# A change to a kernel

A Trainium2 kernel in Tile. Each change is traced through the code before it is run; then its result is given, and at the end why.

## The inputs

From the reference program:

~~~python
kernel_name = 'mk_recurrent_d2_jaxref_r8_1f1211'
~~~

The reference program's inputs, by name, type and shape:

~~~text
L0_attn_x: float32 [16, 256, 128]
L0_attn_Wq: float32 [128, 1024]
L0_attn_Wk: float32 [128, 1024]
L0_attn_Wv: float32 [128, 1024]
L0_attn_Wo: float32 [1024, 128]
L0_attn_bo: float32 [128]
L0_ffn_router_DE: float32 [128, 8]
L0_ffn_w1_eDF: float32 [8, 128, 352]
L0_ffn_w3_eDF: float32 [8, 128, 352]
L0_ffn_w2_eFD: float32 [8, 352, 128]
L0_ffn_ws1_DF: float32 [128, 352]
L0_ffn_ws3_DF: float32 [128, 352]
L0_ffn_ws2_FD: float32 [352, 128]
L1_attn_Wq: float32 [128, 128]
L1_attn_bq: float32 [128]
L1_attn_Wk: float32 [128, 128]
L1_attn_bk: float32 [128]
L1_attn_Wv: float32 [128, 128]
L1_attn_bv: float32 [128]
L1_attn_Wo: float32 [128, 128]
L1_attn_bo: float32 [128]
L1_ffn_wqkv: float32 [2, 128, 1536]
L1_ffn_q_scale: float32 [2, 64]
L1_ffn_k_scale: float32 [2, 64]
L1_ffn_wo: float32 [2, 512, 128]
L1_ffn_ln_g: float32 [2, 128]
L1_ffn_ln_b: float32 [2, 128]
L1_ffn_w1: float32 [2, 128, 682]
L1_ffn_b1: float32 [2, 682]
L1_ffn_w2: float32 [2, 341, 128]
L1_ffn_b2: float32 [2, 128]
~~~

## The kernel

This version passes the check below. Parts that the changes do not touch are left out, as marked.

~~~python
from contextlib import ExitStack
import numpy as np
import concourse.bass as bass
import concourse.tile as tile
from concourse import mybir
from concourse.bass import ds
from concourse.masks import make_identity
from concourse._compat import with_exitstack
F32 = mybir.dt.float32
F32R = mybir.dt.float32r
BF16 = mybir.dt.bfloat16
I32 = mybir.dt.int32
AF = mybir.ActivationFunctionType
ALU = mybir.AluOpType
AX = mybir.AxisListType
PSUM = bass.MemoryType.PSUM
DRAM = bass.MemoryType.DRAM
P = 128
NB = 16
NT = 32
NG = 8
E = 8
F = 352
NBLK = 39
NSH = 3
NPRE = 8
NSE = 5
NEG = -1.0e9
NEGW = -1.0e25
FCH = ((0, 128), (128, 128), (256, 96))
HID = 341
HCH = ((0, 128), (128, 128), (256, 85))
@with_exitstack
def recurrent_kernel(ctx: ExitStack, tc: tile.TileContext, a: dict):
    nc = tc.nc
    mm = nc.tensor.matmul
    V, S, G, SY = nc.vector, nc.scalar, nc.gpsimd, nc.sync
    def mm3(out, ah, al, bh, bl):
        mm(out, ah, bh, start=True, stop=False)
        mm(out, ah, bl, start=False, stop=False)
        mm(out, al, bh, start=False, stop=True)
    def split(hi, lo, src, eng=None):
        if eng is G:
            G.tensor_copy(hi, src)
        else:
            S.copy(hi, src)
        V.tensor_tensor(lo, src, hi.bitcast(F32), ALU.subtract)
    const = ctx.enter_context(tc.tile_pool(name="const", bufs=1))
    big = ctx.enter_context(tc.tile_pool(name="big", bufs=1))
    ps = ctx.enter_context(tc.tile_pool(name="ps", bufs=2, space=PSUM))
    NBANK = {"s": 2, "t": 2, "j": 2, "o": 1, "e": 1}
    third = iter(range(1, 1 << 20))
    def bank(tag, name, shape=(P, 512)):
        if tag == "d":
            tag = "e" if next(third) % 3 == 0 else "j"
        return ps.tile(list(shape), F32, tag=tag, name=name, bufs=NBANK[tag])
    X = big.tile([P, NT, P], F32, name="X")
    Y = big.tile([P, NT, P], F32, name="Y")
    Z = big.tile([P, NT, P], F32, name="Z")
    def rows(t, g):
        return t[:, 4 * g : 4 * g + 4, :]
    def dram_rows(ap, g):
        return ap.rearrange("b (t p) d -> p (b t) d", p=P)[:, 4 * g : 4 * g + 4, :]
    for g in range(NG):
        SY.dma_start(rows(X, g), dram_rows(a["x"], g))
    ident = const.tile([P, P], F32, name="ident")
    make_identity(nc, ident)
    mhalf = const.tile([P, 4], F32, name="mhalf")
    G.memset(mhalf, -0.5)
    ones = const.tile([P, P], F32, name="ones")
    G.memset(ones, 1.0)
    identb = const.tile([P, P], BF16, name="identb")
    V.tensor_copy(identb, ident)
    mW = const.tile([P, 2, 2, P], BF16, name="mW")
    G.memset(mW, 0.0)
    for n, t, off in ((128, 0, 0), (64, 1, 64)):
        m_ = mW[:n, 0, t, :]
        G.affine_select(m_, m_, pattern=[[-1, 128]], compare_op=ALU.is_ge, fill=NEGW, base=off, channel_multiplier=1)
        G.affine_select(m_, m_, pattern=[[1, 128]], compare_op=ALU.is_ge, fill=NEGW, base=64 - off,
                        channel_multiplier=-1)
    V.tensor_copy(mW[64:128, 0, 1, :], mW[64:128, 0, 0, :])
    V.tensor_copy(mW[:, 1, :, :], mW[:, 0, :, :])
    tri = const.tile([P, P], F32, name="tri")
    G.affine_select(tri, ones, pattern=[[1, 128]], compare_op=ALU.is_ge, fill=0.0, base=0,
                    channel_multiplier=-1)
    def bcast_row(name, src, n, pool=const):
        t = pool.tile([P, n], F32, name=name)
        SY.dma_start(t, src.partition_broadcast(P))
        return t
    def after(ins, first):
        if first is not None:
            tc.add_manual_dep(ins.ins, first.ins.name,
                              mybir.DependencyInfo(mybir.DependencyClass.NoSync, mybir.DependencyReason.DATA),
                              reason="order")
    def layer_norm(pool, src, dst, n, tag, first=None):
        st = pool.tile([P, n, 6], F32, tag=tag + "st", name=tag + "st")
        mv = pool.tile([P, n, 2], F32, tag=tag + "mv", name=tag + "mv")
        rs = pool.tile([P, n], F32, tag=tag + "rs", name=tag + "rs")
        for t in range(n):
            after(V.bn_stats(st[:, t, :], src[:, t, :]), first)
            V.bn_aggr(mv[:, t, :], st[:, t, :])
        V.tensor_scalar(rs, mv[:, :, 1], 1e-5, None, ALU.add)
        G.tensor_tensor(rs, rs, mhalf[:, :n], ALU.pow)
        for t in range(n):
            V.tensor_scalar(dst[:, t, :], src[:, t, :], mv[:, t, 0:1], rs[:, t : t + 1],
                            ALU.subtract, ALU.mult)
    def silu_mul(ex, n, w, out, u1, u3):
        S.activation(ex[:n, :w], u1, AF.Silu)
        V.tensor_tensor(out, ex[:n, :w], u3, ALU.mult)
    def causal_head(wk, qks, b, vv, oP, base, b0, vt, hc):
        pS = bank("s", "pS")
        r = slice(base, base + 64)
        q0, qh, ql, k0, kh, kl, stack = qks
        mm(pS[:, 0:128], q0[r, b, :], k0[r, b, :], start=True, stop=True)
        if stack is None:
            mm3(pS[:, 128:384], qh[r, b, :], ql[r, b, :], kh[r, b0 : b0 + 256], kl[r, b0 : b0 + 256])
        else:
            qs, ks = stack
            mm(pS[:, 128:384], ql[r, b, :], kh[r, b0 : b0 + 256], start=True, stop=False)
            mm(pS[:, 128:384], qs[:, base // 64, b, :], ks[:, base // 64, b0 : b0 + 256], start=False, stop=True)
        Pt = wk.tile([P, 384], F32, tag="Pt", name="Pt", bufs=6)
        nm = wk.tile([P, 2], F32, tag="nm", name="nm", bufs=6)
        su = wk.tile([P, 2], F32, tag="su", name="su", bufs=6)
        parts = (slice(0, 128), slice(128, 384))
        for i, c in enumerate(parts):
            V.tensor_tensor_reduce(out=Pt[:, c], in0=pS[:, c], in1=mC[:, c], op0=ALU.add, op1=ALU.min,
                                   scale=-1.0, scalar=3.0e38, accum_out=nm[:, i : i + 1])
            S.activation(Pt[:, c], Pt[:, c], AF.Exp, bias=nm[:, i : i + 1], scale=-1.0, accum_out=su[:, i : i + 1])
        V.reciprocal(su, su)
        for i, c in enumerate(parts):
            G.tensor_scalar(Pt[:, c], Pt[:, c], su[:, i : i + 1], 1.0, ALU.mult, ALU.mult)
        pT = bank("t", "pT")
        nc.tensor.transpose(pT[:, 0:128], Pt[:, 0:128], ident)
        nc.tensor.transpose(pT[:, 128:256], Pt[:, 128:256], ident)
        nc.tensor.transpose(pT[:, 256:384], Pt[:, 256:384], ident)
        tT = wk.tile([P, 384], F32, tag="tT", name="tT", bufs=4)
        S.copy(tT, pT[:, 0:384])
        mm(oP[r, b0 : b0 + 256], vv[:, vt, hc : hc + 64], tT[:, 0:256], start=True, stop=False, skip_group_check=True)
        mm(oP[r, b0 + 128 : b0 + 256], vv[:, vt + 1, hc : hc + 64], tT[:, 256:384], start=False, stop=True,
           skip_group_check=True)
    reds = {}
    def window_heads(wk, qT, kT, vv, vs, oP, base, hc, rq, key):
        pS = bank("s", "pS")
        r = slice(base, base + 64)
        mm(pS, identb, mW.rearrange("p a b c -> p (a b c)"), start=True, stop=False, skip_group_check=True)
        for i in range(2):
            q, k = qT[r, i, :], kT[r, i, :]
            c = 256 * i
            mm(pS[:, c : c + 128], q[:, 0:128], k[:, 0:128], start=False, stop=True, skip_group_check=True)
            mm(pS[0:64, c + 128 : c + 256], q[:, 128:192], k[:, 64:192], start=False, stop=True, skip_group_check=True)
            mm(pS[64:128, c + 128 : c + 256], q[:, 192:256], k[:, 128:256], start=False, stop=True, skip_group_check=True)
        Pt = wk.tile([P, 512], F32, tag="Pt", name="Pt", bufs=4)
        nm = wk.tile([P, 2, 2], F32, tag="nm", name="nm", bufs=6)
        su = wk.tile([P, 4], F32, tag="su", name="su", bufs=6)
        reds[key] = V.tensor_reduce(nm, pS.rearrange("p (i t n) -> p i t n", i=2, t=2), AX.X, ALU.max)
        V.scalar_tensor_tensor(nm, nm, -1.0, rq, ALU.mult, ALU.mult)
        for i in range(4):
            c = slice(128 * i, 128 * i + 128)
            S.activation(Pt[:, c], pS[:, c], AF.Exp, bias=nm[:, i // 2, i % 2 : i % 2 + 1],
                         scale=rq[:, i // 2, i % 2 : i % 2 + 1], accum_out=su[:, i : i + 1])
        V.reciprocal(su, su)
        for i in range(4):
            c = slice(128 * i, 128 * i + 128)
            G.tensor_scalar(Pt[:, c], Pt[:, c], su[:, i : i + 1], 1.0, ALU.mult, ALU.mult)
        pT = bank("t", "pT")
        for i in range(4):
            nc.tensor.transpose(pT[:, 128 * i : 128 * i + 128], Pt[:, 128 * i : 128 * i + 128], ident)
        tT = wk.tile([P, 2, 256], F32, tag="tT", name="tT", bufs=2)
        S.copy(tT, pT.rearrange("p (i n) -> p i n", i=2))
        for i in range(2):
            h = slice(hc + 128 * i, hc + 128 * i + 64)
            mm(oP[r, i, 0:128], vv[:, 0, h], tT[:, i, 0:128], start=True, stop=True)
            mm(oP[r, i, 128:192], vs[:, h], tT[:, i, 128:192], start=True, stop=True)
            mm(oP[r, i, 192:256], vv[:, 1, h], tT[:, i, 192:256], start=True, stop=True)
    def weave(main, side, n):
        for _ in main:
            for _ in range(n):
                next(side, None)
        for _ in side:
            pass
    l0 = ctx.enter_context(ExitStack())
    xp = l0.enter_context(tc.tile_pool(name="xnT", bufs=1))
    xq = l0.enter_context(ExitStack())
    x0 = xq.enter_context(tc.tile_pool(name="xnT0", bufs=1))
    dr = ctx.enter_context(tc.tile_pool(name="dram", bufs=1, space=DRAM))
    xT = [[p_.tile([P, NT * P // 2], F32R, name=f"xT{i}{n}") for n in "hl"] for i, p_ in enumerate((x0, xp))]
    def xcols(g, t=None):
        o = 512 * (g % 4) + (0 if t is None else t * P)
        return [w[:, o : o + (512 if t is None else P)] for w in xT[g // 4]]
    wsh = xp.tile([P, 2, F], F32R, name="wsh")
    wsl = xp.tile([P, 2, F], F32R, name="wsl")
    ws2 = xp.tile([P, 3, P], F32, name="ws2")
    posi = const.tile([P, NT], I32, name="posi")
    bei = xp.tile([P, NBLK], I32, name="bei")
    rt = xp.tile([P, 2, E], F32R, name="rt")
    xb = dr.tile([NBLK * P, P], F32, name="xb")
    yb = dr.tile([NBLK * P, P], F32, name="yb")
    xs = dr.tile([NB, P, 2, 256], F32, name="xs")
    wdp = l0.enter_context(ExitStack())
    wd = wdp.enter_context(tc.tile_pool(name="wD", bufs=1))
    cw = wdp.enter_context(tc.tile_pool(name="awork", bufs=2))
    dwp = l0.enter_context(ExitStack())
    dw = dwp.enter_context(tc.tile_pool(name="dwork", bufs=2))
    csx = dwp.enter_context(ExitStack())
    cs = csx.enter_context(tc.tile_pool(name="asmall", bufs=1))
    mC = wd.tile([P, 384], F32, name="mC")
# ... lines 207 to 210 left out
    wv = wd.tile([P, 2, 1024], F32R, tag="wv", name="wv")
    wqk = [wd.tile([P, 2, 2, 512], F32R, tag=f"wqk{h}", name=f"wqk{h}") for h in range(2)]
    def attn_weights(h):
        for i, n in enumerate("qkv"):
            w = cw.tile([P, 512], F32, tag="wstg", name="wst2", bufs=3)
            S.dma_start(w, a[f"L0_attn_W{n}"][:, h * 512 : h * 512 + 512])
            p = [wqk[h][:, i, k, :] if i < 2 else wv[:, k, h * 512 : h * 512 + 512] for k in range(2)]
            split(*p, w)
    def norm_group(g):
        layer_norm(cw, rows(X, g), rows(Z, g), 4, "ln")
        tp = bank("t", "tp")
        for t in range(4):
            nc.tensor.transpose(tp[:, t * P : t * P + P], Z[:, 4 * g + t, :], ident)
        split(*xcols(g), tp)
    norm_group(0)
    attn_weights(0)
    norm_group(1)
    attn_weights(1)
    woh = dw.tile([P, 8, P], F32R, name="woh", bufs=1)
    wol = dw.tile([P, 8, P], F32R, name="wol", bufs=1)
    boD = bcast_row("boD", a["L0_attn_bo"], P, wd)
    for h in range(2):
        w = cw.tile([P, 4, P], F32, tag="wstg", name="wst2", bufs=3)
        SY.dma_start(w, a["L0_attn_Wo"].rearrange("(c p) d -> p c d", p=P)[:, 4 * h : 4 * h + 4, :])
        S.mul(woh[:, 4 * h : 4 * h + 4, :], w, 0.5)
        V.scalar_tensor_tensor(wol[:, 4 * h : 4 * h + 4, :], w, 0.5, woh[:, 4 * h : 4 * h + 4, :].bitcast(F32),
                               ALU.mult, ALU.subtract)
    V.tensor_scalar(boD, boD, 0.5, None, ALU.mult)
    rtr = cs.tile([P, E], F32, name="rtr")
    SY.dma_start(rtr, a["L0_ffn_router_DE"])
    ws13 = cs.tile([P, 2, F], F32, tag="ws13", name="ws13")
    SY.dma_start(ws13[:, 0, :], a["L0_ffn_ws1_DF"])
    SY.dma_start(ws13[:, 1, :], a["L0_ffn_ws3_DF"])
    for c, (o, n) in enumerate(FCH):
        SY.dma_start(ws2[:n, c, :], a["L0_ffn_ws2_FD"][o : o + n, :])
    zr = cs.tile([P, P], F32, name="zr")
    G.memset(zr, 0.0)
    S.dma_start(xb.rearrange("(k p) d -> p k d", p=P),
                zr.rearrange("p (o d) -> p o d", o=1).to_broadcast([P, NBLK, P]))
    vbuf, qk, oTs, pas = {}, {}, {}, {}
    ds2 = None
    DQ = DK = SY
    def d_front(g, hp):
        xh, xl = xcols(g)
        if hp % 2 == 0:
            vv = vbuf[g, hp // 2] = dw.tile([P, 4, 256], F32, tag="vv", name="vv", bufs=3)
            wc_ = slice(128 * hp, 128 * hp + 256)
            for t in range(0, 4, 2):
                pv = bank("d", "pv", (P, 2, 256))
                for i in range(2):
                    mm3(pv[:, i, :], *xcols(g, t + i), wv[:, 0, wc_], wv[:, 1, wc_])
                V.tensor_copy(vv[:, t : t + 2, :], pv)
                yield
        wq, wk = ([wqk[hp // 4][:, i, k, 128 * (hp % 4) : 128 * (hp % 4) + 128] for k in range(2)] for i in range(2))
        q0 = dw.tile([P, 2, P], F32, tag="q0", name="q0")
        qh = dw.tile([P, 2, P], F32R, tag="qh", name="qh")
        ql = dw.tile([P, 2, P], F32R, tag="ql", name="ql")
        pq = bank("d", "pq", (P, 2, 2, P))
        mm3(pq.rearrange("p b t d -> p (b t d)"), *wq, xh, xl)
        S.mul(q0, pq[:, :, 0, :], 0.125)
        S.mul(qh, pq[:, :, 1, :], 0.125)
        V.scalar_tensor_tensor(ql, pq[:, :, 1, :], 0.125, qh.bitcast(F32), ALU.mult, ALU.subtract)
        yield
        k0 = dw.tile([P, 2, P], F32, tag="k0", name="k0")
        kh = dw.tile([P, 512], F32R, tag="kh", name="kh")
        kl = dw.tile([P, 512], F32R, tag="kl", name="kl")
        pk = bank("d", "pk")
        mm3(pk, *wk, xh, xl)
        V.tensor_copy(kh, pk)
        V.tensor_copy(k0, pk.rearrange("p (b t) -> p b t", b=2)[:, :, 0:128])
        V.tensor_tensor(kl, pk, kh.bitcast(F32), ALU.subtract)
        stack = None
        if ds2 is not None:
            qs = ds2.tile([P, 2, 2, P], F32R, tag="qs", name="qs")
            ks = ds2.tile([P, 2, 512], F32R, tag="ks", name="ks")
            lo, hi = slice(0, 64), slice(64, 128)
            for h, own, far in ((0, lo, hi), (1, hi, lo)):
                DQ.dma_start(qs[own, h].bitcast(F32), qh[own].bitcast(F32))
                DQ.dma_start(qs[far, h].bitcast(F32), qh[own].bitcast(F32))
                DK.dma_start(ks[own, h].bitcast(F32), kh[own].bitcast(F32))
                DK.dma_start(ks[far, h].bitcast(F32), kl[own].bitcast(F32))
            stack = (qs, ks)
        qk[g, hp] = (q0, qh, ql, k0, kh, kl, stack)
        yield
    def d_heads(g, hp):
        if hp % 4 == 0:
            oTs[g] = (dw.tile([P, 4, 512], F32R, tag="oTh", name="oTh", bufs=1),
                      dw.tile([P, 4, 512], F32R, tag="oTl", name="oTl", bufs=1))
        qks = qk.pop((g, hp))
        vv = vbuf[g, hp // 2]
        oP = bank("o", "oP")
        for b in range(2):
            for h in range(2):
                causal_head(dw, qks, b, vv, oP, 64 * h, 256 * b, 2 * b, (hp % 2) * 128 + 64 * h)
                yield
        oh, ol = oTs[g]
        split(oh[:, hp % 4, :], ol[:, hp % 4, :], oP)
        if hp % 4 == 3:
            po = bank("o", "po")
            for c in range(4):
                w = slice(hp - 3 + c, hp - 2 + c)
                wh, wl = (t[:, w, :].rearrange("p o d -> p (o d)") for t in (woh, wol))
                mm(po, wh, oh[:, c, :], start=c == 0, stop=False)
                mm(po, wh, ol[:, c, :], start=False, stop=False)
                mm(po, wl, oh[:, c, :], start=False, stop=c == 3)
            pa = cw.tile([P, 512], F32, tag="wstg", name="pa", bufs=3)
            if hp == 3:
                S.copy(pa, po)
                pas[g] = pa
            else:
                V.tensor_tensor(pa, po, pas.pop(g), ALU.add)
                tp = bank("t", "tpo")
                for t in range(4):
                    nc.tensor.transpose(tp[:, t * P : t * P + P], pa[:, t * P : t * P + P], ident)
                V.tensor_tensor(rows(Y, g), tp.rearrange("p (t d) -> p t d", t=4),
                                boD.unsqueeze(1).to_broadcast([P, 4, P]), ALU.add)
    def chain(*gens):
        for g_ in gens:
            yield from g_
    units = [(g, hp) for g in range(NG) for hp in range(8)]
    def d_units(lo, hi, more=iter(()), last=False):
        if lo == 0:
            for _ in d_front(*units[0]):
                pass
        for i in range(lo, hi):
            side = d_front(*units[i + 1]) if i + 1 < len(units) else iter(())
            for _ in d_heads(*units[i]):
                next(side, None)
                next(side, None)
                next(more, None)
            for _ in side:
                pass
        if last:
            for _ in more:
                pass
    d_units(0, 2)
    for g in range(2, NG):
        norm_group(g)
    split(rt[:, 0, :], rt[:, 1, :], rtr)
    split(wsh, wsl, ws13)
    sc = cs.tile([P, NT, E], F32, name="sc")
    def scores():
        for g in range(NG):
            psc = bank("d", "psc", (P, 4, 2, E))
            for t in range(4):
                xh, xl = xcols(g, t)
                mm(psc[:, t], xh, rt, start=True, stop=False)
                mm(psc[:, t], xl, rt, start=False, stop=True)
            V.tensor_reduce(sc[:, 4 * g : 4 * g + 4, :], psc.rearrange("p t a e -> p t e a"), AX.X, ALU.add)
            yield
            yield
    d_units(2, 8, scores(), True)
    mx = cs.tile([P, NT], F32, name="mx")
    V.tensor_reduce(mx, sc, AX.X, ALU.max)
    wgt = cs.tile([P, E], F32, name="wgt")
    for e in range(E):
        G.memset(wgt[:, e : e + 1], float(E - e))
    eq = cs.tile([P, NT, E], F32, tag="ws13", name="eq")
    V.tensor_tensor(eq, sc, mx.unsqueeze(2).to_broadcast([P, NT, E]), ALU.is_equal)
    V.tensor_tensor(eq, eq, wgt.unsqueeze(1).to_broadcast([P, NT, E]), ALU.mult)
    fx = cs.tile([P, NT], F32, name="fx")
    V.tensor_reduce(fx, eq, AX.X, ALU.max)
    oh = cs.tile([P, E, NT], F32, name="oh")
    V.tensor_tensor(oh.rearrange("p e t -> p t e"), eq, fx.unsqueeze(2).to_broadcast([P, NT, E]), ALU.is_equal)
    ohb = cs.tile([P, E * NT], BF16, name="ohb")
    V.tensor_copy(ohb, oh.rearrange("p e t -> p (e t)"))
    trib = cs.tile([P, P], BF16, name="trib")
    G.affine_select(trib, ones, pattern=[[1, 128]], compare_op=ALU.is_gt, fill=0.0, base=0,
                    channel_multiplier=-1)
    oneb = cs.tile([P, P], BF16, name="oneb")
# ... lines 381 to 384 left out
    tot = cs.tile([P, E * NT], F32, name="tot")
    V.tensor_copy(tot, prk[:, 1, :])
    zz = cs.tile([P, E * NT], F32, name="zz")
    G.memset(zz, 0.0)
    cum = cs.tile([P, E, NT], F32, name="cum")
    V.tensor_tensor_scan(cum.rearrange("p e t -> p (e t)"), tot, zz, 0.0, ALU.add, ALU.add)
    bef = cs.tile([P, E + 1], F32, name="bef")
    V.memset(bef[:, 0:1], 0.0)
    V.tensor_copy(bef[:, 1 : E + 1], cum[:, :, NT - 1])
    cnt = cs.tile([P, E], F32, name="cnt")
    V.tensor_tensor(cnt, bef[:, 1 : E + 1], bef[:, 0:E], ALU.subtract)
    nbi = cs.tile([P, E], I32, name="nbi")
    V.tensor_scalar(nbi, cnt, 127.0, None, ALU.add)
    V.tensor_scalar(nbi, nbi, 7, None, ALU.arith_shift_right)
    nbf = cs.tile([P, E], F32, name="nbf")
    V.tensor_copy(nbf, nbi)
    pbk = cs.tile([P, E], F32, name="pbk")
    V.tensor_tensor_scan(pbk, nbf, zz[:, 0:E], 0.0, ALU.add, ALU.add)
    pad = cs.tile([P, E], F32, name="pad")
    V.tensor_tensor(pad, pbk, nbf, ALU.subtract)
    V.scalar_tensor_tensor(pad, pad, 128.0, bef[:, 0:E], ALU.mult, ALU.subtract)
    dst = cs.tile([P, E, NT], F32, tag="ws13", name="dst")
    V.tensor_tensor(dst.rearrange("p e t -> p (e t)"), cum.rearrange("p e t -> p (e t)"), tot, ALU.subtract)
    V.tensor_tensor(dst.rearrange("p e t -> p (e t)"), dst.rearrange("p e t -> p (e t)"), prk[:, 0, :], ALU.add)
    V.tensor_tensor(dst, dst, pad.unsqueeze(2).to_broadcast([P, E, NT]), ALU.add)
    V.tensor_tensor(dst, dst, oh, ALU.mult)
    pos = cs.tile([P, NT], F32, name="pos")
    V.tensor_reduce(pos, dst.rearrange("p e t -> p t e"), AX.X, ALU.add)
    V.tensor_copy(posi, pos)
    bk = cs.tile([P, NBLK], F32, name="bk")
    G.iota(bk, pattern=[[1, NBLK]], base=0, channel_multiplier=0, allow_small_or_imprecise_dtypes=True)
    bex = cs.tile([P, NBLK, E], F32, tag="ws13", name="bex")
    V.tensor_tensor(bex, bk.unsqueeze(2).to_broadcast([P, NBLK, E]),
                    pbk.unsqueeze(1).to_broadcast([P, NBLK, E]), ALU.is_ge)
    bef2 = cs.tile([P, NBLK], F32, name="bef2")
    V.tensor_reduce(bef2, bex, AX.X, ALU.add)
    V.tensor_scalar(bei, bef2, float(E - 1), None, ALU.min)
    gate = cw.tile([P, NT], F32, name="gate", bufs=1)
    S.activation(gate, mx, AF.Exp, scale=-1.0)
    V.tensor_scalar(gate, gate, 1.0, None, ALU.add)
    V.reciprocal(gate, gate)
    def scatter():
        sct = []
        for g in range(NG):
            gx = cw.tile([P, 4, P], F32, tag="gx", name="gx")
            tc.keep_in_program_order(
                G.tensor_tensor(gx, Z[:, 4 * g : 4 * g + 4, :],
                                gate[:, 4 * g : 4 * g + 4].unsqueeze(2).to_broadcast([P, 4, P]), ALU.mult))
            yield
            for t in range(4):
# ... lines 435 to 437 left out
                for j in sct:
                    tc.declare_no_dep(i.ins, j, reason="every token has a row of its own")
                sct.append(i.ins)
                tc.keep_in_program_order(i)
                yield
# ... lines 443 to 445 left out
    ds2 = dwp.enter_context(tc.tile_pool(name="dstack", bufs=2))
    d_units(14, 60, sca, True)
    stage = []
    def stage_weights(*tiles):
        for t in tiles:
            for i in range(t.shape[1] // F):
                e, k = divmod(len(stage), 2)
                w = t[:, F * i : F * i + F]
                SY.dma_start(w, a[f"L0_ffn_w{2 * k + 1}_eDF"][e])
                stage.append(w)
    stage_weights(wd.tile([P, 2048], F32, tag="wqk0", name="wswqk0"),
                  cw.tile([P, F], F32, tag="wst1", name="wst1", bufs=1))
    d_units(60, 62)
    stage_weights(wd.tile([P, 2048], F32, tag="wv", name="wswv"))
    d_units(62, 63)
    stage_weights(wd.tile([P, 2048], F32, tag="wqk1", name="wswqk1"))
    d_units(63, 64)
    def shared(gs, tiles, tags, tanh=False):
        for g in gs:
            xh, xl = xcols(g)
            md, ex = tiles()
            for c, (o, n) in enumerate(FCH):
                u1, u3 = bank(tags[0], "u1"), bank(tags[1], "u3")
                mm3(u1[:n], wsh[:, 0, o : o + n], wsl[:, 0, o : o + n], xh, xl)
                mm3(u3[:n], wsh[:, 1, o : o + n], wsl[:, 1, o : o + n], xh, xl)
                if tanh:
                    th = ex()[:n]
                    S.activation(th, u1[:n], AF.Tanh, scale=0.5)
                    V.scalar_tensor_tensor(th, th, 1.0, u1[:n], ALU.add, ALU.mult)
                    V.scalar_tensor_tensor(md[c][:n], th, 0.5, u3[:n], ALU.mult, ALU.mult)
                else:
                    silu_mul(ex(), n, 512, md[c][:n], u1[:n], u3[:n])
                yield
            o_ = bank(tags[2], "osh", (P, 4, P))
            for t in range(4):
                for c, (o, n) in enumerate(FCH):
                    mm(o_[:, t, :], md[c][:n, t * P : t * P + P], ws2[:n, c, :], start=c == 0, stop=c == 2)
            S.copy(rows(Z, g), o_)
    def aw_tiles():
        mid = [cw.tile([P, 512], F32, tag="wstg", name="mida", bufs=3) for _ in range(3)]
        return mid, lambda: cw.tile([P, 512], F32, tag="gx", name="exa")
# ... lines 487 to 490 left out
    def attn_consts(l, raw):
        wAh = wa.tile([P, 3, 512], F32R, tag="wAh", name="wAh")
        wAl = wa.tile([P, 3, 512], F32R, tag="wAl", name="wAl")
        for i in range(3):
            split(wAh[:, i, :], wAl[:, i, :], raw[i])
        qsc = wa.tile([P, 2, 64], F32, tag="qsc", name="qsc")
        SY.dma_start(qsc[:, 0, :], a["L1_ffn_q_scale"][l].partition_broadcast(P))
        SY.dma_start(qsc[:, 1, :], a["L1_ffn_k_scale"][l].partition_broadcast(P))
        rot = wa.tile([P, 2, 4, 64], F32, tag="rot", name="rot")
# ... lines 500 to 506 left out
    with ExitStack() as pm:
        pr_ = pm.enter_context(ExitStack())
        ck = pr_.enter_context(tc.tile_pool(name="ckin", bufs=2, side="right"))
        wc = pr_.enter_context(tc.tile_pool(name="wC", bufs=1, side="right"))
        w13h = wc.tile([P, E, 2, F], F32R, name="w13h")
        w13l = wc.tile([P, E, 2, F], F32R, name="w13l")
        w2e = wc.tile([P, E, 3, P], F32, name="w2e")
        G.memset(w2e[64:128, :, 2, :], 0.0)
        mds = [wc.tile([P, 384], F32, name=f"md{i}") for i in range(3)]
# ... lines 516 to 519 left out
        for i, w in enumerate(stage):
            hi, lo = w13h[:, i // 2, i % 2, :], w13l[:, i // 2, i % 2, :]
            S.copy(hi, w)
            (G if i % 4 == 3 else V).tensor_tensor(lo, w, hi.bitcast(F32), ALU.subtract)
        kin = {}
        def load_blocks(k0):
            n = min(4, NBLK - k0)
            xk = ck.tile([P, 4, P], F32, tag="xk", name="xk", bufs=1)
            SY.dma_start(xk[:, :n, :], xb[k0 * P : (k0 + n) * P, :].rearrange("(k p) d -> p k d", p=P))
            tp = bank("e", "tpk")
            for i in range(n):
                nc.tensor.transpose(tp[:, i * P : i * P + P], xk[:, i, :], ident)
            kh = ck.tile([P, 512], F32R, tag="kh", name="kh")
            kl = ck.tile([P, 512], F32R, tag="kl", name="kl")
            split(kh[:, : n * P], kl[:, : n * P], tp[:, : n * P])
            for i in range(n):
                kin[k0 + i] = (kh[:, i * P : i * P + P], kl[:, i * P : i * P + P])
        ev = {}
        def up_block(k):
            ev[k] = v = nc.tensor.value_load(bei[0:1, k : k + 1], min_val=0, max_val=E - 1)
            kh, kl = kin[k]
            u1, u3 = bank("s", "uk1"), bank("j", "uk3")
            for h, u in enumerate((u1, u3)):
                mm3(u[:, 0:F], kh, kl, w13h[:, ds(v, 1), h, :].rearrange("p o f -> p (o f)"),
                    w13l[:, ds(v, 1), h, :].rearrange("p o f -> p (o f)"))
            silu_mul(ck.tile([P, 512], F32, tag="ex", name="ex"), P, F, mds[k % 3][:, 0:F], u1[:, 0:F], u3[:, 0:F])
        outs = {}
        def down_block(k):
            tm = bank("t", "tm")
            for c in range(3):
                nc.tensor.transpose(tm[:, c * P : c * P + P], mds[k % 3][:, c * P : c * P + P], ident)
            mt = cw.tile([P, 384], F32, tag="mt", name="mt")
            S.copy(mt, tm[:, 0:384])
            if k % 4 == 0:
                outs[0] = bank("o", "ok", (P, 4, P))
# ... lines 555 to 557 left out
            if k % 4 == 3 or k == NBLK - 1:
                n = k % 4 + 1
                ob = cw.tile([P, 4, P], F32, tag="ob", name="ob")
                S.copy(ob[:, :n, :], outs[0][:, :n, :])
                S.dma_start(yb[(k - n + 1) * P : (k + 1) * P, :].rearrange("(k p) d -> p k d", p=P), ob[:, :n, :])
        load_blocks(0)
# ... lines 564 to 566 left out
        cw = pm.enter_context(tc.tile_pool(name="cwork", bufs=2))
        raw = [cw.tile([P, 512], F32, name=f"wraw{i}", bufs=1) for i in range(3)]
        for i, w in enumerate(raw):
            SY.dma_start(w, a["L1_ffn_wqkv"][0, :, 512 * i : 512 * i + 512])
        for k in range(NBLK + 1):
            if k % 4 == 0 and k + 4 < NBLK:
                load_blocks(k + 4)
            if k < NBLK:
# ... lines 575 to 577 left out
        def cw_tiles():
            mid = cw.tile([P, 3, 512], F32, tag="mid", name="mid")
            return [mid[:, c, :] for c in range(3)], lambda: cw.tile([P, 512], F32, tag="ex", name="ex")
# ... lines 581 to 583 left out
        wa = ctx.enter_context(tc.tile_pool(name="wA", bufs=1, side="right"))
        acon = attn_consts(0, raw)
    xq.close()
    wf = ctx.enter_context(tc.tile_pool(name="wF", bufs=1, side="right"))
    fw = ctx.enter_context(tc.tile_pool(name="fwork", bufs=2, side="right"))
    eqkv, est, saved = {}, {}, set()
    fin, fmid, gin = {}, {}, {}
    def gather(g, first=None):
        gt = fw.tile([P, 4, P], F32, tag="gt", name="gt", bufs=1)
        for t in range(4):
            G.indirect_dma_start(
                out=gt[:, t, :], out_offset=None, in_=yb[:, :],
                in_offset=bass.IndirectOffsetOnAxis(ap=posi[:, 4 * g + t : 4 * g + t + 1], axis=0))
        after(V.tensor_tensor(gt, gt, rows(Z, g), ALU.add), first)
        th = fw.tile([P, 4, P], F32, tag="gth", name="gth", bufs=1)
        S.activation(th, gt, AF.Tanh, scale=0.5)
        V.scalar_tensor_tensor(th, th, 1.0, gt, ALU.add, ALU.mult)
        V.tensor_tensor(th, th, rows(Y, g), ALU.mult)
        V.tensor_tensor(rows(X, g), rows(X, g), th, ALU.add)
    def f_front_a(l, b, con):
        wAh, wAl, rot = con
        if l == 0:
# ... lines 606 to 609 left out
            yield
        tp = bank("j", "tpy")
        for t in range(2):
            nc.tensor.transpose(tp[:, t * P : t * P + P], Y[:, 2 * b + t, :], ident)
        hhl = fw.tile([P, 2, 257], F32R, tag="hh", name="hhl")
        hh, hl = hhl[:, 0, :], hhl[:, 1, :]
        G.memset(hhl[64:128, :, 0:1].bitcast(F32), 0.0)
        for r, o in ((slice(0, 64), 0), (slice(64, 128), 1)):
            split(hh[r, o : o + 256], hl[r, o : o + 256], tp[r, 0:256])
            if l == 0:
                SY.dma_start(xs[b, r], hhl[r, :, o : o + 256].bitcast(F32))
# ... lines 621 to 623 left out
        vv = fw.tile([P, 2, 512], F32, tag="vvf", name="vvf", bufs=3)
        ss = fw.tile([P, 2, 2, 8], F32, tag="ss", name="ss")
        t1s = []
        for t in range(2):
            c = slice(t * P, t * P + P)
            t1 = fw.tile([P, 2, 512], F32, tag="t1", name="t1", bufs=4)
            t1s.append(t1)
            for i in range(2):
                pj = bank("j", "pjf")
                mm3(pj, hh[:, c], hl[:, c], wAh[:, i, :], wAl[:, i, :])
                sq = fw.tile([P, 512], F32, tag="sq", name="sq")
                S.activation(sq, pj, AF.Square)
                t2 = fw.tile([P, 8, 2, 32], F32, tag="t2", name="t2")
                V.tensor_tensor(t1[:, i, :].rearrange("p (h d) -> p h d", d=64), pj.rearrange("p (h d) -> p h d", d=64),
                                rot[:, t, i, :].unsqueeze(1).to_broadcast([P, 8, 64]), ALU.mult)
                V.tensor_tensor(t2, pj.rearrange("p (h r d) -> p h r d", r=2, d=32)[:, :, ::-1, :],
                                rot[:, t, 2 + i, :].rearrange("p (o r d) -> p o r d", o=1, r=2)
                                .to_broadcast([P, 8, 2, 32]), ALU.mult)
                G.tensor_tensor(t1[:, i, :], t1[:, i, :], t2.rearrange("p h r d -> p (h r d)"), ALU.add)
                V.tensor_reduce(ss[:, t, i, :], sq.rearrange("p (h d) -> p h d", d=64), AX.X, ALU.add)
                yield
            pv = bank("j", "pvf")
            mm3(pv, hh[:, c], hl[:, c], wAh[:, 2, :], wAl[:, 2, :])
            S.copy(vv[:, t, :], pv)
            yield
        vs = fw.tile([P, 512], F32, tag="vs", name="vs", bufs=3)
# ... lines 650 to 652 left out
    def f_front_b(b):
        vv, vs, ss, t1s = fmid.pop(b)
        qT = fw.tile([P, 4, 256], F32, tag="qTf", name="qTf")
        kT = fw.tile([P, 4, 256], F32, tag="kTf", name="kTf")
        ssf = ss.rearrange("p a b c -> p (a b c)")
        rn = fw.tile([P, 2, 2, 8], F32, tag="rn", name="rn")
        hf = fw.tile([P, 32], F32, tag="hf", name="hf")
# ... lines 660 to 668 left out
        for t in range(2):
            c = slice(t * P, t * P + P)
            t1h = t1s[t][:, 1, :].rearrange("p (h d) -> p h d", d=64)
            G.tensor_tensor(t1h, t1h, rn[:, t, 1, :].unsqueeze(2).to_broadcast([P, 8, 64]), ALU.mult)
            for i, dT in enumerate((qT, kT)):
                tq = bank("t", "tqk")
                for hp in range(4):
                    nc.tensor.transpose(tq[:, hp * P : hp * P + P], t1s[t][:, i, hp * P : hp * P + P], ident)
                S.copy(dT[:, :, c], tq.rearrange("p (h t) -> p h t", t=P))
                yield
        fin[b] = (qT, kT, vv, vs, rn)
    def fw_tiles():
        m01 = fw.tile([P, 2, 512], F32, tag="oTf", name="m01")
        m2 = fw.tile([P, 512], F32, tag="tT", name="m2", bufs=2)
        return (m01[:, 0, :], m01[:, 1, :], m2), lambda: fw.tile([P, 512], F32, tag="Pt", name="exf", bufs=4)
# ... lines 684 to 689 left out
    we = ctx.enter_context(tc.tile_pool(name="wE", bufs=1))
    ew = ctx.enter_context(tc.tile_pool(name="ework", bufs=2))
    wTh = we.tile([P, 3, P], F32R, name="wTh")
    wTl = we.tile([P, 3, P], F32R, name="wTl")
    woT = we.tile([P, P], F32, name="woT")
    bqk = we.tile([P, 3, P], F32, name="bqk")
    boE = bcast_row("boE", a["L1_attn_bo"], P, we)
    for i, n in enumerate("qkvo"):
        w = ew.tile([P, P], F32, tag="dd", name="wl")
        SY.dma_start(w, a[f"L1_attn_W{n}"])
        tp = bank("e", "tpw", (P, P))
        nc.tensor.transpose(tp, w, ident)
        if n == "o":
            V.tensor_copy(woT, tp)
        else:
            split(wTh[:, i, :], wTl[:, i, :], tp)
            SY.dma_start(bqk[:, i, :], a[f"L1_attn_b{n}"].partition_broadcast(P))
    bm = we.tile([P, 9, 16], F32, name="bm")
# ... lines 708 to 711 left out
        G.affine_select(o_, i_, pattern=neg, compare_op=ALU.is_ge, fill=0.0, base=0, channel_multiplier=1)
        G.affine_select(o_, o_, pattern=pat, compare_op=ALU.is_ge, fill=0.0, base=7, channel_multiplier=-1)
    bmf = bm.rearrange("p a b -> p (a b)")
    def e_front(b):
        thl = ew.tile([P, 2, 256], F32R, tag="th", name="thl")
        th, tl = thl[:, 0, :], thl[:, 1, :]
        SY.dma_start(thl.bitcast(F32), xs[b])
        for t in range(2):
            c = slice(t * P, t * P + P)
            pj = bank("e", "pj", (P, 3, P))
            mm3(pj.rearrange("p a d -> p (a d)"), th[:, c], tl[:, c], wTh.rearrange("p a d -> p (a d)"),
                wTl.rearrange("p a d -> p (a d)"))
            qkv = ew.tile([P, 4, P], F32, tag="qkv", name="qkv", bufs=4)
            after(V.tensor_tensor(qkv[:, 0:3, :], pj, bqk, ALU.add), reds.get((0, 0, 0)) if b == 0 else None)
            G.memset(qkv[:, 3, 0:16], 1.0)
            en = ew.tile([P, 2, P], F32, tag="en", name="en")
# ... lines 728 to 730 left out
            kv = ew.tile([P, 16, 8, 8], F32, tag="kv", name="kv", bufs=2)
            k_, v_ = (qkv[:, i, :].rearrange("p (h e) -> p h e", e=8) for i in (1, 2))
            G.tensor_tensor(kv, k_.unsqueeze(2).to_broadcast([P, 16, 8, 8]),
                            v_.unsqueeze(3).to_broadcast([P, 16, 8, 8]), ALU.mult)
            eqkv[b, t] = (qkv, kv)
            yield
    def e_back(b):
        for t in range(2):
            qkv, kv = eqkv.pop((b, t))
            q_ = qkv[:, 0, :].rearrange("p (h e) -> p h e", e=8)
            kvf = kv.rearrange("p h e d -> p (h e d)")
            pr = ew.tile([P, 16, 8, 8], F32, tag="pr", name="pr", bufs=1)
            for i in range(2):
                pc = bank("e", "pc")
                mm(pc, tri, kvf[:, 512 * i : 512 * i + 512], start=True, stop=True)
                V.tensor_tensor(pr[:, 8 * i : 8 * i + 8], pc.rearrange("p (h e d) -> p h e d", e=8, d=8),
                                q_[:, 8 * i : 8 * i + 8].unsqueeze(2).to_broadcast([P, 8, 8, 8]), ALU.mult)
            cc = bank("e", "cc", (P, 272))
            pk, pst = cc[:, 0:128], cc[:, 128:272]
            mm(pk, tri, qkv[:, 1, :], start=True, stop=True)
            if t == 0:
                mm(pst, qkv[:, 1, :], qkv[:, 2:4, :].rearrange("p a d -> p (a d)")[:, 0:144], start=True, stop=True)
            else:
                mm(pst, qT1, est[b], start=True, stop=True)
            nd = ew.tile([P, 9, 16], F32, tag="nd", name="nd")
            ndf = nd.rearrange("p a b -> p (a b)")
            ndh = ndf[:, 0:128].rearrange("p (h e) -> p h e", e=8)
            dd = ew.tile([P, P], F32, tag="dd", name="dd")
# ... lines 759 to 761 left out
            if t == 0:
                est[b] = ew.tile([P, 144], F32, tag="st", name="st")
                V.tensor_tensor(est[b], pst, bmf, ALU.mult)
            else:
                V.tensor_tensor(ndf, ndf, pst, ALU.add)
            yield
            V.tensor_scalar(nd[:, 8, :], nd[:, 8, :], 1e-6, None, ALU.add)
            V.reciprocal(nd[:, 8, :], nd[:, 8, :])
            V.tensor_tensor(ndh, ndh, nd[:, 8, :].unsqueeze(2).to_broadcast([P, 16, 8]), ALU.mult)
            od = bank("e", "od", (P, 3, P))
            nc.tensor.transpose(od[:, 0, :], ndf[:, 0:128], ident)
            oT1 = ew.tile([P, P], F32, tag="oT1", name="oT1")
            S.copy(oT1, od[:, 0, :])
            if t == 0:
                nc.tensor.transpose(od[:, 2, :], eqkv[b, 1][0][:, 0, :], ident)
                qT1 = ew.tile([P, P], F32, tag="qT1", name="qT1")
                S.copy(qT1, od[:, 2, :])
            mm(od[:, 1, :], oT1, woT, start=True, stop=True)
            V.tensor_tensor(Z[:, 2 * b + t, :], od[:, 1, :], boE, ALU.add)
            yield
    def e_stream(bs):
        back = iter(())
        for b in (*bs, None):
            while b is not None and b < NB and b not in saved:
                yield
            front = e_front(b) if b is not None else iter(())
            live = True
            while live:
                live = False
                for s_, n in ((back, 2), (front, 1)):
                    for _ in range(n):
                        if next(s_, 0) != 0:
                            live = True
                            yield
            back = e_back(b) if b is not None else None
    def f_heads(l, b, woF):
        qT, kT, vv, vs, rn = fin.pop(b)
        oT = fw.tile([P, 4, 256], F32, tag="oTf", name="oTf")
        for h2 in range(2):
            oP = bank("o", "oPf", (P, 2, 256))
            hp = slice(2 * h2, 2 * h2 + 2)
            for h in range(2):
                hd = 4 * h2 + h
                window_heads(fw, qT[:, hp, :], kT[:, hp, :], vv, vs, oP, 64 * h, hd * 64,
                             rn[:, :, 0, hd : hd + 3 : 2].rearrange("p t i -> p i t"), (l, b, hd))
                yield
            S.copy(oT[:, hp, :], oP)
        pf = bank("o", "pff", (P, 2, P))
        for t in range(2):
            for c in range(4):
                mm(pf[:, t, :], oT[:, c, t * P : t * P + P], woF[:, c, :], start=c == 0, stop=c == 3)
        ys = Y[:, 2 * b : 2 * b + 2, :]
        V.tensor_tensor(ys, ys, pf, ALU.add)
    def ffn_consts(l):
        wBh = wf.tile([P, 2, HID], F32R, tag="wBh", name="wBh")
        wBl = wf.tile([P, 2, HID], F32R, tag="wBl", name="wBl")
        w1s = wf.tile([P, 2, HID], F32, tag="wst", name="w1s")
        SY.dma_start(w1s, a["L1_ffn_w1"][l].rearrange("d (a f) -> d a f", a=2))
        lgb = wf.tile([P, 2], F32, tag="lgb", name="lgb")
        SY.dma_start(lgb[:, 0:1], a["L1_ffn_ln_g"][l].rearrange("(d o) -> d o", o=1))
        SY.dma_start(lgb[:, 1:2], a["L1_ffn_ln_b"][l].rearrange("(d o) -> d o", o=1))
        b1t = wf.tile([P, 6], F32, tag="b1t", name="b1t")
        pb = bank("j", "pb", (P, 6))
        b1v = wf.tile([P, 6], F32, tag="b1v", name="b1v")
        for i in range(2):
            for c, (o, n) in enumerate(HCH):
                q_ = slice(3 * i + c, 3 * i + c + 1)
                SY.dma_start(b1t[:n, q_], a["L1_ffn_b1"][l, HID * i + o : HID * i + o + n].rearrange("(d o) -> d o", o=1))
                mm(pb[:n, q_], w1s[:, i, o : o + n], lgb[:, 1:2], start=True, stop=True)
                V.tensor_tensor(b1v[:n, q_], b1t[:n, q_], pb[:n, q_], ALU.add)
        V.tensor_scalar(w1s, w1s, lgb[:, 0:1], None, ALU.mult)
        split(wBh, wBl, w1s)
        w2F = wf.tile([P, 3, P], F32, tag="w2F", name="w2F")
        for c, (o, n) in enumerate(HCH):
            SY.dma_start(w2F[:n, c, :], a["L1_ffn_w2"][l, o : o + n, :])
        b2b = wf.tile([P, P], F32, tag="b2b", name="b2b")
        SY.dma_start(b2b, a["L1_ffn_b2"][l].partition_broadcast(P))
        return wBh, wBl, b1v, w2F, b2b
    def g_front(g):
        hx = fw.tile([P, 4, P], F32, tag="t2", name="hx")
# ... lines 842 to 849 left out
        tp = bank("t", "tph")
        for t in range(4):
            nc.tensor.transpose(tp[:, t * P : t * P + P], hx[:, t, :], ident)
        hT = fw.tile([P, 2, 512], F32R, tag="t1", name="hTf", bufs=4)
# ... lines 854 to 856 left out
    def g_up(l, g, con):
        wBh, wBl, b1v, w2F, b2b = con
        hT = gin.pop(g)
        m01 = fw.tile([P, 2, 512], F32, tag="oTf", name="m01")
        m2 = fw.tile([P, 512], F32, tag="tT", name="m2", bufs=2)
        md = (m01[:, 0, :], m01[:, 1, :], m2)
        for c, (o, n) in enumerate(HCH):
# ... lines 864 to 866 left out
            ge = fw.tile([P, 512], F32, tag="Pt", name="ge", bufs=4)
# ... lines 868 to 877 left out
        if l == 1:
            th = fw.tile([P, 4, P], F32, tag="vs", name="thz", bufs=3)
# ... lines 880 to 885 left out
    for l in range(2):
        woF = wf.tile([P, 4, P], F32, tag="woF", name="woF")
        SY.dma_start(woF, a["L1_ffn_wo"][l].rearrange("(c p) d -> p c d", p=P))
        def f_side(b):
            if b + 1 < NB:
                yield from f_front_b(b + 1)
            if b + 2 < NB:
                yield from f_front_a(l, b + 2, acon)
            else:
                yield from g_front(b + 2 - NB)
# ... lines 896 to 905 left out
        def g_side():
            for g in range(2, NG):
                yield from g_front(g)
                yield
        def next_attn():
            nonlocal acon
            raw = [fw.tile([P, 512], F32, tag="Pt", name="wraw", bufs=4) for _ in range(3)]
            for i, w in enumerate(raw):
                SY.dma_start(w, a["L1_ffn_wqkv"][1, :, 512 * i : 512 * i + 512])
            acon = attn_consts(1, raw)
            yield
            yield from f_front_a(1, 0, acon)
            yield from f_front_b(0)
            yield from f_front_a(1, 1, acon)
# ... lines 920 to 956 left out
_INS = [
# ... lines 958 to 964 left out
def build(nc, shapes, debug=()):
    a = {}
    for name, shape in shapes.items():
        a[name] = nc.dram_tensor(f"in_{name}_dram", shape, F32, kind="ExternalInput").ap()
    a["x"] = a["L0_attn_x"]
    a["out"] = nc.dram_tensor("out_0_dram", (NB, 256, P), F32, kind="ExternalOutput").ap()
    for d in debug:
        a[d] = nc.dram_tensor(d, (NB, 256, P), F32, kind="ExternalOutput").ap()
    with tile.TileContext(nc, schedule_with_timeline_sim=True) as tc:
        recurrent_kernel(tc, a)
def kernel(**inputs):
    import concourse.bacc as bacc
    from concourse.bass_utils import run_bass_kernel_spmd
    nc = bacc.Bacc("TRN2", target_bir_lowering=False, num_devices=1)
    arrays = {n: np.ascontiguousarray(inputs[n]) for n in _INS}
    arrays["rot"] = rotary_tables()
    build(nc, {n: v.shape for n, v in arrays.items()})
    r = run_bass_kernel_spmd(nc, [{f"in_{n}_dram": v for n, v in arrays.items()}], core_ids=[0])
    return r.results[0]["out_0_dram"]
~~~

## The check

Each version is built for the chip and then run in the instruction-level simulator with its race detector on. The run must end, and the outputs must be finite and agree with the reference within bounds. A version can fail by a data race, a semaphore race, a deadlock, NaN or inf, wrong values, a read of memory that it has not written, or a refusal by the build. The simulator fills memory that was never written with NaN and refuses most reads of bytes that still belong to an earlier tile. Tile gives a tile its slot at its first write; tiles of one tag take their slots in the order in which the code first writes them, while other ready work may be reordered; a deadlock over slots is found when the kernel is built.

## Change 1, to the kernel above

~~~diff
--- before.py
+++ after.py
@@ -247,6 +247,7 @@
     G.memset(zr, 0.0)
     S.dma_start(xb.rearrange("(k p) d -> p k d", p=P),
                 zr.rearrange("p (o d) -> p o d", o=1).to_broadcast([P, NBLK, P]))
+    later = []
     vbuf, qk, oTs, pas = {}, {}, {}, {}
     ds2 = None
     DQ = DK = SY
@@ -302,28 +303,33 @@
         for b in range(2):
             for h in range(2):
                 causal_head(dw, qks, b, vv, oP, 64 * h, 256 * b, 2 * b, (hp % 2) * 128 + 64 * h)
+                if later and 2 * b + h == 0:
+                    d_out(*later.pop())
                 yield
         oh, ol = oTs[g]
         split(oh[:, hp % 4, :], ol[:, hp % 4, :], oP)
         if hp % 4 == 3:
-            po = bank("o", "po")
-            for c in range(4):
-                w = slice(hp - 3 + c, hp - 2 + c)
-                wh, wl = (t[:, w, :].rearrange("p o d -> p (o d)") for t in (woh, wol))
-                mm(po, wh, oh[:, c, :], start=c == 0, stop=False)
-                mm(po, wh, ol[:, c, :], start=False, stop=False)
-                mm(po, wl, oh[:, c, :], start=False, stop=c == 3)
-            pa = cw.tile([P, 512], F32, tag="wstg", name="pa", bufs=3)
-            if hp == 3:
-                S.copy(pa, po)
-                pas[g] = pa
-            else:
-                V.tensor_tensor(pa, po, pas.pop(g), ALU.add)
-                tp = bank("t", "tpo")
-                for t in range(4):
-                    nc.tensor.transpose(tp[:, t * P : t * P + P], pa[:, t * P : t * P + P], ident)
-                V.tensor_tensor(rows(Y, g), tp.rearrange("p (t d) -> p t d", t=4),
-                                boD.unsqueeze(1).to_broadcast([P, 4, P]), ALU.add)
+            later.append((g, hp))
+    def d_out(g, hp):
+        oh, ol = oTs[g]
+        po = bank("d", "po")
+        for c in range(4):
+            w = slice(hp - 3 + c, hp - 2 + c)
+            wh, wl = (t[:, w, :].rearrange("p o d -> p (o d)") for t in (woh, wol))
+            mm(po, wh, oh[:, c, :], start=c == 0, stop=False)
+            mm(po, wh, ol[:, c, :], start=False, stop=False)
+            mm(po, wl, oh[:, c, :], start=False, stop=c == 3)
+        pa = cw.tile([P, 512], F32, tag="wstg", name="pa", bufs=3)
+        if hp == 3:
+            S.copy(pa, po)
+            pas[g] = pa
+        else:
+            V.tensor_tensor(pa, po, pas.pop(g), ALU.add)
+            tp = bank("t", "tpo")
+            for t in range(4):
+                nc.tensor.transpose(tp[:, t * P : t * P + P], pa[:, t * P : t * P + P], ident)
+            V.tensor_tensor(rows(Y, g), tp.rearrange("p (t d) -> p t d", t=4),
+                            boD.unsqueeze(1).to_broadcast([P, 4, P]), ALU.add)
     def chain(*gens):
         for g_ in gens:
             yield from g_
@@ -460,6 +466,7 @@
     d_units(62, 63)
     stage_weights(wd.tile([P, 2048], F32, tag="wqk1", name="wswqk1"))
     d_units(63, 64)
+    d_out(*later.pop())
     def shared(gs, tiles, tags, tanh=False):
         for g in gs:
             xh, xl = xcols(g)
~~~

### Trace

1. The hunks in order.
   - Hunk 1 adds a Python list `later = []`. It holds no memory.
   - Hunk 2, in `d_heads`: after the causal head with `2 * b + h == 0`, it calls `d_out(*later.pop())` if `later` is non-empty. The output projection at `hp % 4 == 3` becomes `later.append((g, hp))`.
   - Hunk 2 also adds `d_out(g, hp)`. It touches `oTs[g]` (tags "oTh" and "oTl", bufs=1), `woh`/`wol`, a bank of tag "d" in place of "o", `pa` (tag "wstg", bufs=3), `pas`, `tpo` (tag "t") and `rows(Y, g)`.
   - Hunk 3 adds `d_out(*later.pop())` after `d_units(63, 64)`.

2. Names. `d_heads` calls `d_out`, which is defined after it in the same function body. The first call comes only while a generator runs inside `d_units`, long after both definitions, so the name is bound. `later` is never rebound, only appended to and popped, so the closure works without `nonlocal`.

3. The deferral run by hand. `units` is (g, hp) with hp 0..7 for each g, so unit 3 is (0,3), unit 4 is (0,4), unit 7 is (0,7), unit 8 is (1,0).
   - `d_units(0, 2)` runs units 0 and 1. `later` is empty throughout, so nothing is popped.
   - `d_units(2, 8, ...)` runs units 2 to 7. Unit 3 ends with `later = [(0, 3)]`.
   - Unit 4's first head (b=0, h=0) is traced, then `d_out(0, 3)` is called.
   - Unit 7 ends with `later = [(0, 7)]`, which unit 8's first head pops in `d_units` of a later range.
   - Unit 63 is (7,7); its entry is popped by hunk 3.
   The list never holds more than one entry, and each entry is popped once. The counts close.

4. Which tiles does `d_out` read? It begins with `oh, ol = oTs[g]`, looked up at call time and keyed by g only. The writer of that key is the head of `d_heads`: `if hp % 4 == 0: oTs[g] = (dw.tile(... name="oTh", bufs=1), dw.tile(... name="oTl", bufs=1))`. This runs for hp 0 and for hp 4 of the same g. Question: does the key still name the tiles of hp 0..3 when `d_out(g, 3)` runs?

5. The trip at units 3 and 4, line by line.
   - At (0,0), `oTs[0]` becomes pair A. Units (0,0) to (0,3) write A with `split(oh[:, hp % 4, :], ol[:, hp % 4, :], oP)` at indices 0, 1, 2, 3.
   - `later.append((0, 3))`.
   - `d_heads(0, 4)` starts: `hp % 4 == 0` holds, and `oTs[0]` becomes pair B, new tiles with no write yet.
   - `causal_head(...)` for b=0, h=0 is traced. It writes into `oP` and its own work tiles, not into B.
   - `2 * b + h == 0` and `later` is non-empty, so `d_out(0, 3)` runs. `oh, ol = oTs[0]` gives pair B.
   - `mm(po, wh, oh[:, c, :], start=c == 0, stop=False)` for c = 0..3 reads all of B's hi half, and the next matmul reads B's lo half.
   - B's first write is `split(oh[:, 0, :], ...)`, after all four heads of (0,4), later in the code. Index 3 is written only at (0,7).
   So the projection of hp 0..3 reads tiles to which nothing has been written. No line between the allocation of B and this read writes it.

6. What those bytes hold. Tags "oTh" and "oTl" have one slot each, and A held them. A has its last access in the split of (0,3), since its intended reader now reads B. Tile gives B its slot at its first write, and no write precedes the read, so the operand is either without bytes of its own or is laid over bytes of A that B never wrote. Both are a read of memory never written under that tile, or still holding another tile's data. The data dependence on A's split is not recorded either, because the reads name B. The fault repeats for every g at hp 3, eight times in all.

7. The other half: `d_out(g, 7)`. It is called from unit (g+1, 0), whose allocation sets `oTs[g + 1]`, another key. `oTs[g]` still names pair B of g, written at indices 0..3 by (g,4)..(g,7). The new pair of g+1 shares the single slot, but its first write is the split at the end of (g+1,0), after `d_out`'s reads in code order. That write waits for them and the reads wait for nothing later. This half is sound, and so is the last call for (7,7), since no unit follows.

8. Bank change. `po = bank("d", "po")` takes "e" or "j" by the shared counter `third`. `po` is written by twelve matmuls as one accumulation group over its whole bank, `start` at c == 0. It is read by `S.copy(pa, po)` or the add, then is done. The group is alone in its bank, so no other `first_mm` clears its bits; the Trainium skill's PSUM page makes a zero region one bank by the written quadrants. Its readers follow directly, so no hold spans a wait for another tile of tag "j" or "e".

9. Tag "o" loses `po`. `oP` of the running unit is open while `d_out` is traced; under the old tag "o" with one bank this would have waited on itself, and the move to "d" avoids that.

10. `pas`. `d_out(g, 3)` stores `pas[g]`, `d_out(g, 7)` pops it; the order holds from step 3. `pa` has three "wstg" slots. `aw_tiles` takes three of that tag, but it is defined after hunk 3's call, by which time the last `pas` entry has been popped. `cw` is rebound only inside `pm`, after the last `d_out`. Lines 487 to 490 and 443 to 445 are left out; nothing here rests on them.

11. `rows(Y, g)` is written in `d_out(g, 7)`; for g = 7 that is hunk 3's call, ahead of the printed readers in `gather` and `f_front_a`. `woh` and `wol` in `dw` are not closed before it in the printed code.

12. Weighing. One fault stands: `oTs[g]` is replaced by (g,4) before the deferred `d_out(g, 3)` looks it up, so the matmuls read unwritten tiles. It holds on every schedule, since it lies in which tile the operand names. Wrong values would follow only if such a read were let through; a builder that stops on a tile without a slot is a smaller possibility. The forecast is failure by a read of memory never written or still another tile's.

Verdict before the run: it reads memory that it has not written, or goes out of bounds (chance of passing: 2 in 100).

### Result

The version read memory that it had not written, or went out of bounds.

~~~text
RuntimeError: Attempt to read data for sbuf tensor oTh_966 (id: 167) accessed memory that's potentially conflicting with
  - oTh_281 (line 298, id: 56)
~~~

## Trying a fix

Step 5 found this: `d_out(0, 3)` looks up `oTs[0]` after unit (0,4) rebinds it. The message's oTh_966 fits the unwritten pair B; oTh_281, from line 298, fits pair A in the single slot. The allocation must follow that lookup, just before the split that first writes it.

~~~diff
--- before.py
+++ after.py
@@ -295,7 +295,4 @@
         yield
     def d_heads(g, hp):
-        if hp % 4 == 0:
-            oTs[g] = (dw.tile([P, 4, 512], F32R, tag="oTh", name="oTh", bufs=1),
-                      dw.tile([P, 4, 512], F32R, tag="oTl", name="oTl", bufs=1))
         qks = qk.pop((g, hp))
         vv = vbuf[g, hp // 2]
@@ -307,4 +304,7 @@
                     d_out(*later.pop())
                 yield
+        if hp % 4 == 0:
+            oTs[g] = (dw.tile([P, 4, 512], F32R, tag="oTh", name="oTh", bufs=1),
+                      dw.tile([P, 4, 512], F32R, tag="oTl", name="oTl", bufs=1))
         oh, ol = oTs[g]
         split(oh[:, hp % 4, :], ol[:, hp % 4, :], oP)
~~~

Each deferred projection now finds the pair its four units wrote, and the next pair's first split comes after those reads, so one slot suffices. No tile or byte is added. The remaining risk is a second fault in the bank rotation or in left-out lines using tags "wstg" or "d". The printed holds on those tags drain in code order, so a pass is likely. Chance of passing: 90 in 100.

The patched version passed the check.

The run confirms that the projection now reads written tiles; the patched version was not run on a chip. The patch cures the fault and keeps both the deferral and the bank of tag "d". It gives up no part of the change. The single slot still makes the next pair's first `split` wait for the deferred reads. Storing the pair in `later` beside `(g, hp)` would be another place to mend.

## Why change 1 failed

The deciding rule is that a tile's bytes belong to it only from its own write. It comes from the check's text and the message. Before the change the projection followed the fourth `split` in the same call, ahead of any rebinding of `oTs[g]`, and that protected it.

Chip harm is unclear and not run: the shared slot may still hold the wanted values, and nothing printed settles whether the read waits for the old pair's last split.

The trace in hindsight. Steps 4 and 5 decided it, and they hold. Step 6 gave two possibilities, no bytes of its own or bytes of the old pair; the message settles the second. Recounts hold: 12 matmuls in `po`, eight occurrences, one entry in `later` at most. Step 9's "would have waited on itself" is a guess about code that was not built; nothing rests on it. Step 3's pop at unit 8 lies in a `d_units` call among left-out lines, so step 10's "nothing here rests on them" goes too far for the counts of step 3; the fault does not need that pop. The patched version's pass agrees with step 7, which found the `hp == 7` half sound, and shows no second fault.

To carry over. When a consumer is deferred past later loop trips, check that the dictionary key it looks up at call time still names the tile its producer filled, particularly where the key omits an index that triggers reallocation.
